# A change to a kernel

A Trainium2 kernel in raw Bass. Each change is traced through the code before it is run; then its result is given, and at the end why.

## The inputs

From the reference program:

~~~python
kernel_name = 'mk_metaformer_d1_conv_nhwc256_r4_3808c6'
~~~

The reference program's inputs, by name, type and shape:

~~~text
x: float32 [4, 32, 32, 64]
L0_conv_ln_g: float32 [64]
L0_conv_ln_b: float32 [64]
L0_conv_in_proj_w: float32 [256, 64]
L0_conv_conv_w: float32 [128, 4]
L0_conv_conv_b: float32 [128]
L0_conv_x_proj_w: float32 [36, 128]
L0_conv_dt_proj_w: float32 [128, 4]
L0_conv_dt_proj_b: float32 [128]
L0_conv_A_log: float32 [128, 16]
L0_conv_D: float32 [128]
L0_conv_out_proj_w: float32 [64, 128]
L0_conv_proj_w: float32 [64, 64]
L0_conv_proj_b: float32 [64]
L0_conv_skip_scale: float32 [1]
L0_ffn_gate_w: float32 [64, 8]
L0_ffn_gate_b: float32 [8]
L0_ffn_w1: float32 [8, 64, 256]
L0_ffn_b1: float32 [8, 256]
L0_ffn_w2: float32 [8, 256, 64]
L0_ffn_b2: float32 [8, 64]
~~~

## The kernel

This version passes the check below. Parts that the changes do not touch are left out, as marked.

~~~python
from contextlib import ExitStack
import concourse.bass as bass
from concourse import mybir
ALU = mybir.AluOpType
ACT = mybir.ActivationFunctionType
AX = mybir.AxisListType.X
F32 = mybir.dt.float32
BF16 = mybir.dt.bfloat16
I32 = mybir.dt.int32
P = 128
B, H, W, C = 4, 32, 32, 64
L = H * W
T = L // P
DI = 2 * C
N = 16
R = 4
TAPS = 4
HALF = 512
E, F = 8, 256
CAP = (B * L * 5 // 4 + E - 1) // E
ET = CAP // P
LN_C_EPS, LN_EPS = 1e-6, 1e-5
R_ONE, R_RES, R_PRB, R_ID, ROW = C, C + 1, 2 * C + 1, 2 * C + 2, 2 * C + 3
NOWHERE = 1 << 20
SENT = 16 * (T + 1)
class Chain:
    def __init__(self, eng, sem, turn, steps):
        self.eng, self.sem, self.base, self.steps, self.n = eng, sem, turn * steps, steps, 0
    def __call__(self, ins):
        self.n += 1
        assert self.n <= self.steps
        ins.then_inc(self.sem, 1)
        self.eng.wait_ge(self.sem, self.base + self.n)
    def end(self):
        assert self.n == self.steps, (self.n, self.steps)
def metaformer_layer(nc, x, ln_g, ln_b, in_proj_w, conv_w, conv_b, x_proj_w, dt_proj_w, dt_proj_b, A_log,
                     D, out_proj_w, proj_w, proj_b, skip_scale, gate_w, gate_b, w1, b1, w2, b2, out):
# ... lines 38 to 40 left out
    slots_dram = nc.dram_tensor("slots", (E * CAP, ROW), F32, kind="Internal").ap()
    with ExitStack() as ctx:
        def sb(name, shape, dt=F32):
            return ctx.enter_context(nc.sbuf_tensor(name, shape, dt))
        def sem(name):
            return ctx.enter_context(nc.semaphore(name))
        Bp = ctx.enter_context(nc.psum_tensor("Bp", [P, L], F32))
        Cp = ctx.enter_context(nc.psum_tensor("Cp", [P, L], F32))
        Yp = ctx.enter_context(nc.psum_tensor("Yp", [P, L], F32))
        M0 = ctx.enter_context(nc.psum_tensor("M0", [P, HALF], F32))
        M1 = ctx.enter_context(nc.psum_tensor("M1", [P, HALF], F32))
# ... lines 52 to 73 left out
        dtb = sb("dtb", [P, 1])
# ... lines 75 to 100 left out
        PW = sb("PW", [C + 1, C])
# ... lines 102 to 105 left out
        du = sb("du", [P, B, L])
# ... lines 107 to 115 left out
        tabs = sb("tabs", [P, L])
        trel = sb("trel", [P, L])
        te = sb("te", [P, L])
        dA = sb("dA", [P, 3, L])
        bx = sb("bx", [P, 2, L])
# ... lines 121 to 130 left out
        rows = sb("rows", [P, T, ROW])
# ... lines 132 to 136 left out
        before = sb("before", [P, E, T + 1], BF16)
# ... lines 138 to 140 left out
        def within(buf, start, *dims):
            size = 1
            for d in dims:
                size *= d
            flat = buf[:, :, :].rearrange("p a l -> p (a l)")[:, start:start + size]
            names = "abcd"[:len(dims)]
            if len(dims) == 1:
                return flat
            return flat.rearrange(f"p ({' '.join(names)}) -> p {' '.join(names)}",
                                  **{k: d for k, d in zip(names[1:], dims[1:])})
# ... lines 151 to 159 left out
        h1 = within(prod, 4 * CAP, 2, CAP)
        ye = within(dA, 0, 4, ET, C)
        yo = within(dA, 4 * ET * C, 2, ET, C)
        fin = within(dA, 2 * L, ET, C).bitcast(I32)
        x_first, x_rest = sem("x_first"), sem("x_rest")
        w_first, w_in, late_in = sem("w_first"), sem("w_in"), sem("late_in")
        pool_const, pool_init = sem("pool_const"), sem("pool_init")
        sel_done, taps_done = sem("sel_done"), sem("taps_done")
        conv_tr, conv_ev, w_fold, w_tr, w_ev, w_mm, w_ready, aneg_done, a_exp = map(
            sem, "conv_tr conv_ev w_fold w_tr w_ev w_mm w_ready aneg_done a_exp".split())
        n_sum, n_mean, n_xm, n_sq, n_var, n_rstd, n_z = map(sem, "n_sum n_mean n_xm n_sq n_var n_rstd n_z".split())
        (f_z, f_tr, f_top, f_mx, f_xcr, f_mz, f_zr, f_silu, f_gate, f_skx, f_bc, f_hi, f_rest, f_mid, f_lo, f_btr,
         f_parts, f_dt, f_am, f_ln, f_sq, f_less, f_high, f_pick, f_delta, f_du) = map(sem, (
             "f_z f_tr f_top f_mx f_xcr f_mz f_zr f_silu f_gate f_skx f_bc f_hi f_rest f_mid f_lo f_btr "
             "f_parts f_dt f_am f_ln f_sq f_less f_high f_pick f_delta f_du").split())
        s_B, s_mul, s_dA, s_scan, s_C, s_ccp, s_pD, s_pP, s_sum = map(sem, (
            "s_B s_mul s_dA s_scan s_C s_ccp s_pD s_pP s_sum").split())
        (b_yt, b_yg, b_op, b_y2, b_sum, b_xm, b_sq, b_var, b_n2, b_tr, b_n2T, b_pr, b_t1, b_sum3, b_sq3,
         b_var3, b_h3, b_tr3, b_h3T, b_gate, b_ld, b_ex, b_oh, b_pos, b_idx, b_pool, b_dve, b_dve2, b_dve3, b_sent) = map(sem, (
             "b_yt b_yg b_op b_y2 b_sum b_xm b_sq b_var b_n2 b_tr b_n2T b_pr b_t1 b_sum3 b_sq3 "
             "b_var3 b_h3 b_tr3 b_h3T b_gate b_ld b_ex b_oh b_pos b_idx b_pool b_dve b_dve2 b_dve3 b_sent").split())
        fill_done = sem("fill_done")
        e_in = [sem(f"e_in{e}") for e in range(E)]
        e_out = [sem(f"e_out{i}") for i in range(2)]
        e_zero, e_tr, e_xT, e_up, e_h0, e_h1, e_dn, e_y, e_yo, e_dve, e_diff = map(sem, (
            "e_zero e_tr e_xT e_up e_h0 e_h1 e_dn e_y e_yo e_dve e_diff").split())
        def at(buf, b):
            return buf[:, bass.ds(b, 1), :].rearrange("p b l -> p (b l)")
        def at_half(buf, b, q):
            return buf[:, bass.ds(b, 1), q * HALF:(q + 1) * HALF].rearrange("p b l -> p (b l)")
        def at_tiles(buf, b):
            return buf[:, bass.ds(b, 1), :, :].rearrange("p b t c -> p (b t) c")
        def over(col, n):
            return col.unsqueeze(2).broadcast_to([P, col.shape[1], n])
        def first(b):
            return isinstance(b, int) and b == 0
        def tiles(psum, n, k=T):
            return psum.rearrange("p (t c) -> p t c", t=k)[:, :, 0:n]
        HB = [slice(0, HALF), slice(HALF, L)]
        def bank(f, stage, q):
            if stage == "rows" or stage == "norm":
                return {"norm": (M0, M1), "rows": (M1,)}[stage][q][:, :]
            if not first(f):
                return (M1 if (stage, q) == ("conv", 0) else M0)[:, :]
            return {"conv": Yp, "gate": Cp, "step": Yp}[stage][:, HB[q]]
        def rows_psum(f):
            return bank(f, "rows", 0)[:, 0:T * 2 * N].rearrange("p (t r) -> p t r", t=T)
# ... lines 207 to 235 left out
        def _(pool):
# ... lines 237 to 256 left out
            po.iota(ids[:, :, :], pattern=[[L, B], [P, T]], base=0, channel_multiplier=1).then_inc(pool_init, 1)
            pool.wait_ge(pool_init, 4)
            pool.wait_ge(fill_done, 1)
            po.affine_select(out=ident[:, :], in_=ident[:, :], compare_op=ALU.not_equal, fill=1.0, base=0,
                             pattern=[[-1, P]], channel_multiplier=1)
# ... lines 262 to 267 left out
            for k in range(3):
                po.affine_select(out=sel1[:, :], in_=sel1[:, :], compare_op=ALU.not_equal, fill=1.0, base=-32 * k,
                                 pattern=[[-1, 2 * N]], channel_multiplier=1).then_inc(pool_const, 1)
                pool.wait_ge(pool_const, k + 1)
            po.tensor_copy(revc[:, :, :], revi[:, :, :]).then_inc(pool_const, 1)
            pool.wait_ge(pool_const, 4)
            pool.wait_ge(fill_done, 2)
            po.dma_start(slots_dram.rearrange("(k p) r -> p k r", p=P),
                         fill[:, :].unsqueeze(1).broadcast_to([P, E * ET, ROW])).then_inc(b_sent, 16)
            def rstd(link, s, var_sum, o):
                link(po.tensor_tensor(s[:, o, :], s[:, var_sum, :], invC[:, 0:T], ALU.mult))
                link(po.tensor_tensor(s[:, o + 1, :], s[:, o, :], eps5[:, :], ALU.add))
                link(po.tensor_tensor(s[:, o + 2, :], s[:, o + 1, :], mhalf[:, 0:T], ALU.pow))
            def input_norm(k, b0, b1):
                c, m = slice(b0 * T, b1 * T), (b1 - b0) * T
                z, xin = (buf[:, b0:b1].rearrange("p b t c -> p (b t) c") for buf in (fz, xs_in))
                pool.wait_ge(n_sum, k + 1)
                po.tensor_tensor(fs[:, 1, c], fs[:, 0, c], invC[:, 0:m], ALU.mult).then_inc(n_mean, 1)
                pool.wait_ge(n_mean, k + 1)
                po.tensor_tensor(z, xin, over(fs[:, 1, c], C), ALU.subtract).then_inc(n_xm, 1)
                pool.wait_ge(n_var, k + 1)
                link = Chain(pool, n_rstd, k, 3)
                link(po.tensor_tensor(fs[:, 3, c], fs[:, 2, c], in_scale[:, 0:m], ALU.mult))
                link(po.tensor_tensor(fs[:, 4, c], fs[:, 3, c], in_eps[:, 0:m], ALU.add))
                link(po.tensor_tensor(fs[:, 5, c], fs[:, 4, c], mhalf[:, 0:m], ALU.pow))
                link.end()
                if k == 1:
                    front(0, 13)
                po.tensor_tensor(z, z, over(fs[:, 5, c], C), ALU.mult).then_inc(n_z, 1)
            def scan(s, n):
                j = n // 2
                pool.wait_ge(s_ccp, 8 * s + j + 1)
                pool.wait_ge(s_scan, 16 * s + n + 1)
                if not (first(s) and j < 2):
                    pool.wait_ge(s_sum, 16 * s + n - 3)
                po.tensor_tensor(prod[:, 2 + j % 2, :], h[:, 1 + j % 2, :], csb[:, j % 2, :],
                                 ALU.mult).then_inc(s_pP, 1)
            def front(f, n):
                if n == 2:
                    if first(f):
                        pool.wait_ge(f_z, 1)
                        pool.wait_ge(w_fold, 1)
                    po.tensor_tensor(at_tiles(fz, f), at_tiles(fz, f), gskip[:, :].unsqueeze(1).broadcast_to([P, T, C]),
                                     ALU.mult)
                    pool.drain()
                    po.tensor_tensor(at_tiles(skx, f), at_tiles(fz, f), bskip[:, :].unsqueeze(1).broadcast_to([P, T, C]),
                                     ALU.add).then_inc(f_skx, 1)
                if n == 13:
                    pool.wait_ge(f_ln, f + 1)
                    po.tensor_tensor(tabs[:, :], yt_free[:, :], tabs[:, :], ALU.subtract).then_inc(f_less, 1)
                    po.tensor_tensor(trel[:, :], trel[:, :], at(du, f), ALU.add).then_inc(f_high, 1)
            def back(g, n):
                if n in (3, 8):
                    k = 0 if n == 3 else 1
                    pool.wait_ge((b_sum, b_sum3)[k], g + 1)
                    o = 10 * k
                    link = Chain(pool, b_pool, 2 * g + k, 4)
                    link(po.tensor_tensor(bs[:, o + 1, :], bs[:, o, :], invC[:, 0:T], ALU.mult))
                    src = (y2[:, :, :], rows[:, :, R_RES:R_RES + C])[k]
                    po.tensor_tensor(bxm[:, :, :], src, over(bs[:, o + 1, :], C), ALU.subtract).then_inc(b_xm, 1)
                    pool.wait_ge(b_xm, 2 * g + k + 1)
                    po.tensor_tensor((n2, rows)[k][:, :, 0:C], bxm[:, :, :], bxm[:, :, :],
                                     ALU.mult).then_inc((b_sq, b_sq3)[k], 1)
                    links[k] = link
                if n in (4, 9):
                    k = 0 if n == 4 else 1
                    o = 10 * k
                    pool.wait_ge((b_var, b_var3)[k], g + 1)
                    link = links[k]
                    rstd(link, bs, o + 2, o + 3)
                    link.end()
                    dst = (n2[:, :, 0:C], rows[:, :, 0:C])[k]
                    po.tensor_tensor(dst, bxm[:, :, :], over(bs[:, o + 5, :], C),
                                     ALU.mult).then_inc((b_n2, b_h3)[k], 1)
                if n == 16:
                    pool.wait_ge(b_idx, g + 1)
                    po.tensor_tensor(slot[:, :], chosen[:, :], zero[:, :], ALU.add)
                    pool.drain()
                    for t in range(T):
                        po.indirect_dma_start(slots_dram[:, :], bass.IndirectOffsetOnAxis(ap=slot[:, t:t + 1], axis=0),
                                              rows[:, t, :], None, bounds_check=last_slot,
                                              oob_is_err=False).then_inc(b_sent, 16)
                    po.dma_start(out_dram[bass.ds(g, 1)].rearrange("b p t c -> p (b t) c"),
                                 rows[:, :, R_RES:R_RES + C]).then_inc(b_sent, 16)
            links = [None, None]
            last_slot = po.to_reg(E * CAP - 1)
            input_norm(0, 0, 1)
            input_norm(1, 1, B)
            front(0, 2)
            def step(s, has_front, has_back):
                for n in range(16):
                    if has_back:
                        back(s - 1, n)
                    if has_front:
                        front(s + 1, n)
                    if n % 2:
                        scan(s, n)
                if has_back:
                    back(s - 1, 16)
            step(0, True, False)
            with pool.Fori(1, B - 1) as s:
                step(s, True, True)
            step(B - 1, False, True)
            for n in range(17):
                back(B - 1, n)
            pool.wait_ge(b_sent, 16 + SENT * B)
            for e in range(E):
                pool.wait_ge(e_yo, e + 1)
                for k in range(ET):
                    po.indirect_dma_start(out_rows, bass.IndirectOffsetOnAxis(
                        ap=xe[e][:, k, R_ID:R_ID + 1].bitcast(I32), axis=0), yo[:, e % 2, k, :], None,
                        bounds_check=B * L - 1, oob_is_err=False).then_inc(e_out[e % 2], 16)
            for i in range(2):
                pool.wait_ge(e_out[i], 16 * ET * len(range(i, E, 2)))
        @block.scalar
        def _(act):
            ac = nc.scalar
            def act_set():
                ac.preload_act_table_set("natural_log_exp_and_others")
            def front(f, n):
                if n == 0:
                    if first(f):
                        act.wait_ge(w_first, 16 * 5)
                    for q in range(2):
                        act.wait_ge(f_tr, 2 * f + q + 1)
                        ac.activation(xnT[0:C, 3 + q * HALF:3 + (q + 1) * HALF], bank(f, "norm", q)[0:C], ACT.Identity,
                                      bias=bcol[:, :], scale=gcol[:, :])
                        ac.activation(xnT[C:P, 2 + q * HALF:2 + (q + 1) * HALF], bank(f, "norm", q)[0:C],
                                      ACT.Identity, bias=bcol[:, :], scale=gcol[:, :]).then_inc(f_top, 1)
                if first(f):
                    if n in (3, 4):
                        q = n - 3
                        act.wait_ge(f_mx, q + 1)
                        ac.activation(u[:, 0, HB[q]], bank(f, "conv", q), ACT.Silu, bias=cb[:, :])
                        ins = ac.activation(yt_free[:, HB[q]], bank(f, "conv", q), ACT.Silu, bias=cb[:, :])
                        if q == 1:
                            ins.then_inc(f_silu, 1)
                    if n in (5, 6):
                        q = n - 5
                        act.wait_ge(f_mz, q + 1)
                        ins = ac.activation(sz[:, 0, HB[q]], bank(f, "gate", q), ACT.Silu)
                        if q == 1:
# ... lines 410 to 412 left out
                else:
                    if n in (3, 4):
                        q = n - 3
                        act.wait_ge(f_mx, 2 * f + q + 1)
                        ac.activation(at_half(u, f, q), bank(f, "conv", q), ACT.Identity, bias=cb[:, :]).then_inc(f_xcr, 1)
                    if n in (5, 6):
                        q = n - 5
                        act.wait_ge(f_mz, 2 * f + q + 1)
                        ac.activation(at_half(sz, f, q), M0[:, :], ACT.Copy).then_inc(f_zr, 1)
                    if n == 7:
                        act.drain()
                        ac.activation(yt_free[:, :], at(u, f), ACT.Silu)
                        ac.activation(at(u, f), at(u, f), ACT.Silu).then_inc(f_silu, 1)
                        ac.activation(at(sz, f), at(sz, f), ACT.Silu).then_inc(f_gate, 1)
                        act_set()
                if n == 9:
                    act.wait_ge(f_bc, f + 1)
                    ac.activation(bc[:, :, 0, :], rows_psum(f), ACT.Copy).then_inc(f_hi, 1)
                if n in (10, 11):
                    q = n - 10
                    act.wait_ge(f_dt, 2 * f + q + 1)
                    ac.activation(tabs[:, HB[q]], bank(f, "step", q), ACT.Abs, bias=dtb[:, :])
                    ac.activation(trel[:, HB[q]], bank(f, "step", q), ACT.Relu, bias=dtb[:, :]).then_inc(f_am, 1)
                if n == 11:
                    act.drain()
                    ac.activation(at(du, f), tabs[:, :], ACT.Exp, scale=-1.0)
                    act.drain()
                    ac.activation(yt_free[:, :], at(du, f), ACT.Copy, bias=1.0)
                if n == 12:
                    act.drain()
                    ac.activation(tabs[:, :], yt_free[:, :], ACT.Ln)
                    ac.activation(yt_free[:, :], yt_free[:, :], ACT.Copy, bias=-1.0).then_inc(f_ln, 1)
                    ac.activation(te[:, :], at(du, f), ACT.Square, scale=0.5 ** 0.5).then_inc(f_sq, 1)
                if n == 13:
                    act.wait_ge(f_btr, f + 1)
                    ac.activation(at(parts, f), M0b[0:96, :], ACT.Copy).then_inc(f_parts, 1)
            def decay(s, n):
                if n >= 3:
                    act.wait_ge(s_scan, 16 * s + n - 2)
                elif not first(s):
                    act.wait_ge(s_scan, 16 * s - (15 - n) % 3)
                ac.activation(dA[:, n % 3, :], delta[:, :], ACT.Exp, scale=aneg[:, n:n + 1]).then_inc(s_dA, 1)
            def scan(s, n):
                if n + 2 < 16:
                    decay(s, n + 2)
                if n % 2:
                    j = n // 2
                    act.wait_ge(s_C, 16 * s + n + 1)
                    if not (first(s) and j < 2):
                        act.wait_ge(s_pP, 8 * s + j - 1)
                    ac.activation(csb[:, j % 2, :], Cp[:, :], ACT.Copy).then_inc(s_ccp, 1)
            def back(g, n):
                if n in (5, 6, 10, 11):
                    k, q = n // 10, (n - 5) % 5
                    act.wait_ge((b_tr, b_tr3)[k], 2 * g + q + 1)
                    ac.activation(bT[:, HB[q]], M1[0:C + 1, :], ACT.Copy).then_inc((b_n2T, b_h3T)[k], 1)
                if n == 14:
                    act.wait_ge(b_ld, g + 1)
                    ac.activation(lex[:, :, :], ld[:, :, :], ACT.Exp).then_inc(b_ex, 1)
            ac.preload_act_table(ACT.Silu)
            def input_norm(k, b0, b1):
                act.wait_ge(n_xm, k + 1)
                ac.activation(squares[:, b0 * T:b1 * T, :], fz[:, b0:b1].rearrange("p b t c -> p (b t) c"),
                              ACT.Square).then_inc(n_sq, 1)
            input_norm(0, 0, 1)
            for n in range(8):
                front(0, n)
            act.wait_ge(w_in, 16 * 13)
            ac.activation(aneg[:, :], alog[:, :], ACT.Exp).then_inc(a_exp, 1)
            input_norm(1, 1, B)
            for n in range(8, 16):
                front(0, n)
            act.wait_ge(aneg_done, 1)
            def step(s, has_front, has_back):
                act.wait_ge(f_delta, s + 1)
                decay(s, 0)
                decay(s, 1)
                for n in range(16):
                    scan(s, n)
                    if has_back and n < 10:
                        back(s - 1, n)
                    if has_front:
                        front(s + 1, n)
                    if has_back and n >= 10:
                        back(s - 1, n)
# ... lines 498 to 503 left out
            def channels(e):
                act.wait_ge(e_tr, e + 1)
                if e >= 2:
                    act.wait_ge(e_up, 2 * (e - 1))
                ac.activation(xT[0:C, e % 2, :], Bp[0:C, 0:CAP], ACT.Copy).then_inc(e_xT, 1)
            channels(0)
            for e in range(E):
                act.wait_ge(e_up, 2 * e + 1)
                if e >= 2:
                    act.wait_ge(e_dn, e - 1)
                ac.activation(h0[:, e % 2, :], Cp[:, 0:CAP], ACT.Relu, bias=b1c[:, 2 * e:2 * e + 1]).then_inc(e_h0, 1)
                act.wait_ge(e_up, 2 * e + 2)
                ac.activation(h1[:, e % 2, :], Yp[:, 0:CAP], ACT.Relu,
                              bias=b1c[:, 2 * e + 1:2 * e + 2]).then_inc(e_h1, 1)
                if e + 1 < E:
                    channels(e + 1)
        @block.tensor
        def _(pe):
            te_ = nc.tensor
            idn = ident[:, :]
            def conv_weights():
                pe.wait_ge(w_first, 16 * 5)
                pe.wait_ge(pool_const, 4)
                te_.transpose(Cp[0:C, 256:384], wi[:, 1, :], idn)
                pe.wait_ge(taps_done, 1)
                te_.transpose(Cp[:, 0:128], taps[:, 0:2, :].rearrange("p k c -> p (k c)"), idn)
                te_.transpose(Cp[:, 128:256], taps[:, 2:4, :].rearrange("p k c -> p (k c)"), idn).then_inc(conv_tr, 1)
            def other_weights():
                te_.transpose(Bp[:, 384:416], xbc[:, :], ident[0:2 * N, 0:2 * N])
                te_.transpose(Bp[0:R, 512:640], dtw[:, :], idn)
                te_.transpose(Bp[:, 640:704], wo[:, :], ident[0:C, 0:C])
                te_.transpose(Bp[0:C, 704:768], pw[:, :], ident[0:C, 0:C])
                te_.transpose(Bp[:, 768:784], b1r[:, :], ident[0:2 * E, 0:2 * E]).then_inc(w_tr, 1)
            def weight_products():
                pe.wait_ge(w_ev, 1)
                te_.matmul(Bp[:, 0:P], xdt[:, :], dtwT[:, :], start=True, stop=True)
                te_.matmul(Bp[0:C + 1, 784:784 + C], gfold[:, :], pwT[:, :], start=True, stop=False)
                te_.matmul(Bp[0:C + 1, 784:784 + C], last1[:, :], pb[:, :], start=False, stop=True).then_inc(w_mm, 1)
                pe.wait_ge(w_ready, 1)
            def front(f, n):
                if n == 0:
                    pe.wait_ge(f_z, f + 1)
                    if not first(f):
                        pe.wait_ge(f_parts, f)
                    for q in range(2):
                        for t in range(4):
                            ins = te_.transpose(bank(f, "norm", q)[0:C + 1, t * P:(t + 1) * P], zt[:, 4 * q + t, :],
                                                idn)
                        ins.then_inc(f_tr, 1)
                if n in (2, 3):
                    q = n - 2
                    pe.wait_ge(f_top, 2 * f + q + 1)
                    if q == 1 and not (isinstance(f, int) and f <= 1):
                        pe.wait_ge(b_y2, f - 1)
                    if first(f):
                        pe.wait_ge(conv_ev, 1)
                    dst = bank(f, "conv", q)
                    te_.matmul(dst, tapA[:, :], xnT[:, q * HALF:(q + 1) * HALF], start=True, stop=False)
                    te_.matmul(dst, tapB[:, :], xnT[:, 2 + q * HALF:2 + (q + 1) * HALF], start=False,
                               stop=True).then_inc(f_mx, 1)
                if n in (4, 5):
                    q = n - 4
                    if not first(f):
                        pe.wait_ge((f_xcr, f_zr)[q], 2 * f - q)
                    te_.matmul(bank(f, "gate", q), wzT[:, :], xnT[0:C, 3 + q * HALF:3 + (q + 1) * HALF], start=True,
                               stop=True).then_inc(f_mz, 1)
                if n in (9, 10):
                    q = n - 9
                    if not first(f):
                        if q == 0:
                            pe.wait_ge(f_zr, 2 * f)
                        else:
                            pe.wait_ge(f_am, 2 * f + 1)
                    te_.matmul(bank(f, "step", q), wdt[:, :], at_half(u, f, q), start=True, stop=True).then_inc(f_dt, 1)
                if n == 8:
                    pe.wait_ge(f_silu, f + 1)
                    if not (isinstance(f, int) and f <= 1):
                        pe.wait_ge(b_t1, f - 1)
                    for t in range(T):
                        ins = te_.matmul(bank(f, "rows", 0)[:, t * 2 * N:(t + 1) * 2 * N], yt_free[:, t * P:(t + 1) * P], bcT[:, :],
                                         start=True, stop=True)
                    ins.then_inc(f_bc, 1)
                if n == 12:
                    pe.wait_ge(f_lo, f + 1)
                    pe.wait_ge(f_am, 2 * f + 2)
                    for t in range(T):
                        ins = te_.transpose(M0b[0:96, t * P:(t + 1) * P],
                                            bc[:, t, :, :].rearrange("p k r -> p (k r)"), identb[:, :])
                    ins.then_inc(f_btr, 1)
            def spread(dst, row, s, done):
                for q in range(2):
                    ins = te_.matmul(dst[:, HB[q]], sel[:, row, :], at_half(parts, s, q), start=True, stop=True)
                ins.then_inc(done, 1)
            def add_state(s, n):
                j = n // 2
                pe.wait_ge((s_pD, s_pP)[n % 2], 8 * s + j + 1)
                if n == 0 and not first(s):
                    pe.wait_ge(b_yt, s)
                for q in range(2):
                    ins = te_.matmul(Yp[:, HB[q]], idn, prod[:, 2 * (n % 2) + j % 2, HB[q]], start=(n == 0),
                                     stop=(n == 15), skip_group_check=True)
                ins.then_inc(s_sum, 1)
            def spread_B(s, n):
                pe.wait_ge(s_mul, 16 * s + n)
                spread(Bp, n, s, s_B)
            def spreads(s, n):
                if n + 2 < 16:
                    spread_B(s, n + 2)
                if n + 1 < 16:
                    pe.wait_ge((s_pD, s_ccp)[n % 2], 8 * s + n // 2 + 1)
                    spread(Cp, N + n + 1, s, s_C)
            def back(g, n):
                if n == 1:
                    pe.wait_ge(b_yg, g + 1)
                    for t in range(T):
                        ins = te_.matmul(M0[:, t * C:(t + 1) * C], yt[:, t * P:(t + 1) * P], woT[:, :], start=True,
                                         stop=True)
                    ins.then_inc(b_op, 1)
                if n in (4, 5, 10, 11):
                    k, q = n // 10, (n - 4) % 6
                    if q == 0:
                        pe.wait_ge((b_n2, b_h3)[k], g + 1)
                        pe.wait_ge((b_y2, b_t1)[k], g + 1)
                    else:
                        pe.wait_ge((b_n2T, b_h3T)[k], 2 * g + 1)
                    src = (n2, rows)[k]
                    for t in range(4):
                        ins = te_.transpose(M1[0:C + 1, t * P:(t + 1) * P], src[:, 4 * q + t, 0:C + 1], idn)
                    ins.then_inc((b_tr, b_tr3)[k], 1)
                if n == 6:
                    pe.wait_ge(b_n2T, 2 * g + 2)
                    for t in range(T):
                        ins = te_.matmul(M1[:, t * C:(t + 1) * C], bT[:, t * P:(t + 1) * P], PW[:, :], start=True,
                                         stop=True)
                    ins.then_inc(b_pr, 1)
                if n == 12:
                    pe.wait_ge(late_in, 16 * 5)
                    pe.wait_ge(b_h3T, 2 * g + 2)
                    for t in range(T):
                        ins = te_.matmul(M1[:, t * E:(t + 1) * E], bT[:, t * P:(t + 1) * P], gw[:, :], start=True,
                                         stop=True)
                    ins.then_inc(b_gate, 1)
                if n == 14:
                    pe.wait_ge(b_oh, g + 1)
                    te_.matmul(M1[:, T * E:2 * T * E], tri[:, :], oh[:, :, 1:T + 1], start=True, stop=False,
                               skip_group_check=True)
                    te_.matmul(M1[:, T * E:2 * T * E], ones[:, :], before[:, :, 0:T], start=False, stop=True,
                               skip_group_check=True).then_inc(b_pos, 1)
            conv_weights()
            for n in range(7):
                front(0, n)
            pe.wait_ge(w_fold, 1)
            other_weights()
            weight_products()
            for n in range(8, 13):
                front(0, n)
            pe.wait_ge(sel_done, 1)
            sums = [[], [0], []] + [[n - 2] for n in range(3, 12)] + [[], [10], [11], [12]]
            def step(s, has_front, has_back):
                pe.wait_ge(f_parts, s + 1)
                if has_back:
                    pe.wait_ge(s_mul, 16 * s)
                spread(Bp, 0, s, s_B)
                if has_back:
                    pe.wait_ge(s_ccp, 8 * s)
                spread(Cp, N, s, s_C)
                if has_back:
                    add_state(s - 1, 13)
                    add_state(s - 1, 14)
                spread_B(s, 1)
                if has_back:
                    add_state(s - 1, 15)
                for n in range(16):
                    for m in sums[n]:
                        add_state(s, m)
                    if has_front:
                        front(s + 1, n)
                    if has_front and n == 1:
                        pe.wait_ge(f_top, 2 * s + 3)
                    if has_front and n == 4:
                        pe.wait_ge(f_xcr, 2 * s + 1)
                    if has_front and n == 10:
                        pe.wait_ge(f_rest, s + 2)
                    if has_back:
                        back(s - 1, n)
                    spreads(s, n)
                if has_back:
                    back(s - 1, 16)
# ... lines 692 to 699 left out
            def turn(e):
                pe.wait_ge(e_in[e], 16)
                if e:
                    pe.wait_ge(e_xT, e)
                for k in range(ET):
                    ins = te_.transpose(Bp[0:C, k * P:(k + 1) * P], xe[e][:, k, 0:C], idn)
                ins.then_inc(e_tr, 1)
            def up(e):
                pe.wait_ge(e_xT, e + 1)
                for k, dst in enumerate((Cp, Yp)):
                    if e:
                        pe.wait_ge((e_h0, e_h1)[k], e)
                    for c in (slice(0, HALF), slice(HALF, CAP)):
                        ins = te_.matmul(dst[:, c], w1s[:, e, k * P:(k + 1) * P], xT[:, e % 2, c], start=True,
                                         stop=True)
                    ins.then_inc(e_up, 1)
            def down(e):
                pe.wait_ge(e_h0, e + 1)
                pe.wait_ge(e_h1, e + 1)
                if e >= 2:
                    pe.wait_ge(e_y, e - 1)
                for k in range(ET):
                    for i, hid in enumerate((h0, h1)):
                        ins = te_.matmul((M0, M1)[e % 2][:, k * C:(k + 1) * C], hid[:, e % 2, k * P:(k + 1) * P],
                                         w2s[:, e, i, :], start=(i == 0), stop=(i == 1))
                ins.then_inc(e_dn, 1)
# ... lines 726 to 738 left out
        def _(dve):
            ve = nc.vector
            X = mybir.AxisListType.X
            def input_sum(k, c):
                dve.wait_ge((x_first, x_rest)[k], 16)
                ve.reduce_sum(fs[:, 0, c], xs_in[:, :, :, :].rearrange("p b t c -> p (b t) c")[:, c, :],
                              X).then_inc(n_sum, 1)
            def input_squares(k, c):
                dve.wait_ge(n_sq, k + 1)
                ve.reduce_sum(fs[:, 2, c], squares[:, c, :], X).then_inc(n_var, 1)
            def normed_tiles(f):
                dve.wait_ge(n_z, 1 if first(f) else 2)
                ve.tensor_copy(zt[:, :, 0:C], at_tiles(fz, f)).then_inc(f_z, 1)
            def front(f, n):
                if n == 9:
                    dve.wait_ge(f_hi, f + 1)
                    ve.tensor_tensor(rest[:, :, :], rows_psum(f), bc[:, :, 0, :], ALU.subtract).then_inc(f_rest, 1)
                    dve.wait_ge(f_rest, f + 1)
                    ve.tensor_copy(bc[:, :, 1, :], rest[:, :, :]).then_inc(f_mid, 1)
                    dve.wait_ge(f_mid, f + 1)
                    ve.tensor_tensor(bc[:, :, 2, :], rest[:, :, :], bc[:, :, 1, :], ALU.subtract).then_inc(f_lo, 1)
                if n == 14:
                    dve.wait_ge(f_less, f + 1)
                    dve.wait_ge(f_sq, f + 1)
                    ve.tensor_scalar(small[:, :], at(du, f), 2.0 ** -10, None, ALU.is_lt)
                    dve.drain()
                    ve.copy_predicated(tabs[:, :], small[:, :], te[:, :]).then_inc(f_pick, 1)
                if n == 15:
                    dve.wait_ge(f_pick, f + 1)
                    dve.wait_ge(f_high, f + 1)
                    if not first(f):
                        dve.wait_ge(s_dA, 16 * f)
                    ve.tensor_tensor(delta[:, :], trel[:, :], tabs[:, :], ALU.subtract).then_inc(f_delta, 1)
                    dve.wait_ge(f_delta, f + 1)
                    ve.tensor_tensor(at(du, f), delta[:, :], at(u, f), ALU.mult).then_inc(f_du, 1)
            def drive(s, n):
                dve.wait_ge(s_B, 16 * s + n + 1)
                ve.tensor_tensor(bx[:, n % 2, :], Bp[:, :], at(du, s), ALU.mult).then_inc(s_mul, 1)
            def scan(s, n):
                j, own = n // 2, n % 2 == 0
                hb = h[:, 0 if own else 1 + j % 2, :]
                if not own and not (first(s) and j < 2):
                    dve.wait_ge(s_pP, 8 * s + j - 1)
                dve.wait_ge(s_mul, 16 * s + n + 1)
                dve.wait_ge(s_dA, 16 * s + n + 1)
                ve.tensor_tensor_scan(hb, dA[:, n % 3, :], bx[:, n % 2, :], 0.0, ALU.mult, ALU.add).then_inc(s_scan, 1)
                if n + 1 < 16:
                    drive(s, n + 1)
                if own:
                    dve.wait_ge(s_scan, 16 * s + n + 1)
                    dve.wait_ge(s_C, 16 * s + n + 1)
                    if not (first(s) and j < 2):
                        dve.wait_ge(s_sum, 16 * s + n - 3)
                    ve.tensor_tensor(prod[:, j % 2, :], Cp[:, :], hb, ALU.mult).then_inc(s_pD, 1)
            def back(g, n):
                if n == 0:
                    dve.wait_ge(s_sum, 16 * g + 16)
                    ve.scalar_tensor_tensor(yt[:, :], at(u, g), Dcol[:, :], Yp[:, :], ALU.mult,
                                            ALU.add).then_inc(b_yt, 1)
                    dve.wait_ge(b_yt, g + 1)
                    dve.wait_ge(f_gate, g + 1)
                    ve.tensor_tensor(yt[:, :], yt[:, :], at(sz, g), ALU.mult).then_inc(b_yg, 1)
                if n == 2:
                    dve.wait_ge(b_op, g + 1)
                    dve.wait_ge(f_skx, g + 1)
                    ve.tensor_tensor(y2[:, :, :], tiles(M0[:, :], C), at_tiles(skx, g), ALU.add).then_inc(b_y2, 1)
                    dve.wait_ge(b_y2, g + 1)
                    ve.reduce_sum(bs[:, 0, :], y2[:, :, :], X).then_inc(b_sum, 1)
                if n in (3, 8):
                    k = n // 8
                    dve.wait_ge((b_sq, b_sq3)[k], g + 1)
                    ve.reduce_sum(bs[:, 10 * k + 2, :], (n2, rows)[k][:, :, 0:C], X).then_inc((b_var, b_var3)[k], 1)
                if n == 7:
                    dve.wait_ge(b_pr, g + 1)
                    dve.wait_ge(b_sent, 16 + SENT * g)
                    t1 = rows[:, :, R_RES:R_RES + C]
                    ve.tensor_tensor(t1, tiles(M1[:, :], C), at_tiles(xs_in, g), ALU.add).then_inc(b_t1, 1)
                    dve.wait_ge(b_t1, g + 1)
                    ve.reduce_sum(bs[:, 10, :], t1, X).then_inc(b_sum3, 1)
                if n == 13:
                    link = Chain(dve, b_dve, g, 3)
                    lg = tiles(M1[:, 0:T * E], E)
                    dve.wait_ge(b_gate, g + 1)
                    link(ve.tensor_reduce(bs[:, 20, :], lg, X, ALU.max))
                    ve.tensor_tensor(ld[:, :, :], lg, over(bs[:, 20, :], E), ALU.subtract).then_inc(b_ld, 1)
                    dve.wait_ge(b_ld, g + 1)
                    link(ve.scalar_tensor_tensor(lrev[:, :, :], ld[:, :, :], 0.0, revc[:, :, :], ALU.is_equal,
                                                 ALU.mult))
# ... lines 827 to 831 left out
                    ve.tensor_tensor_scan(before[:, :, :].rearrange("p e t -> p (e t)"),
                                          resets[:, :, :].rearrange("p e t -> p (e t)"),
                                          oh[:, :, :].rearrange("p e t -> p (e t)"), 0.0, ALU.mult,
                                          ALU.add).then_inc(b_oh, 1)
                    dve.wait_ge(b_oh, g + 1)
                    link(ve.tensor_copy(oh[:, :, 0:1], before[:, :, T:T + 1]))
                    link.end()
                if n == 15:
                    dve.wait_ge(b_ex, g + 1)
                    link = Chain(dve, b_dve3, g, 7)
                    link(ve.reduce_sum(bs[:, 22, :], lex[:, :, :], X))
# ... lines 843 to 845 left out
                    link(ve.tensor_scalar(bs[:, 23, :], bs[:, 21, :], -float(CAP), float(E * CAP), ALU.mult, ALU.add))
                    dve.wait_ge(b_pos, g + 1)
                    link(ve.tensor_tensor(lpo[:, :, :], M1[:, T * E:2 * T * E].rearrange("p (e t) -> p t e", e=E),
                                          oh[:, :, 1:T + 1].rearrange("p e t -> p t e"), ALU.mult))
# ... lines 850 to 853 left out
                    link.end()
                    ve.tensor_tensor(chosen[:, :], bs[:, 26, :], bs[:, 25, :], ALU.add).then_inc(b_idx, 1)
            one, rest_of_x = slice(0, T), slice(T, B * T)
            ve.memset(w1s[C:P, :, :], 0.0)
# ... lines 858 to 873 left out
            ve.tensor_scalar(gskip[:, :], gskip[:, :], skcol[:, :], None, ALU.mult)
            ve.tensor_scalar(bskip[:, :], bskip[:, :], skcol[:, :], None, ALU.mult).then_inc(w_fold, 1)
            input_sum(1, rest_of_x)
            dve.wait_ge(w_tr, 1)
            for dst, src in ((bcT[:, :], Bp[:, 384:416]), (dtwT[:, :], Bp[0:R, 512:640]), (woT[:, :], Bp[:, 640:704]),
                             (pwT[:, :], Bp[0:C, 704:768]), (b1c[:, :], Bp[:, 768:784])):
                ins = ve.tensor_copy(dst, src)
            ins.then_inc(w_ev, 1)
            dve.wait_ge(w_mm, 1)
            ve.tensor_copy(wdt[:, :], Bp[:, 0:P])
            ve.tensor_copy(PW[:, :], Bp[0:C + 1, 784:784 + C]).then_inc(w_ready, 1)
            ve.tensor_copy(sel[:, :, :], sel1[:, :].unsqueeze(2).broadcast_to([96, 2 * N, P])).then_inc(sel_done, 1)
            dve.wait_ge(a_exp, 1)
            ve.tensor_scalar(aneg[:, :], aneg[:, :], -1.0, None, ALU.mult).then_inc(aneg_done, 1)
            input_squares(1, rest_of_x)
            for n in range(4, 16):
                front(0, n)
            def step(s, has_front, has_back):
                dve.wait_ge(f_du, s + 1)
                drive(s, 0)
                if has_front:
                    normed_tiles(s + 1)
                for n in range(16):
                    scan(s, n)
                    if has_back:
                        back(s - 1, n)
                    if has_front:
                        front(s + 1, n)
                if has_back:
                    back(s - 1, 16)
# ... lines 904 to 911 left out
            for e in range(E):
# ... lines 913 to 915 left out
                ve.tensor_tensor(y, tiles((M0, M1)[e % 2][:, 0:ET * C], C, ET),
                                 b2s[:, e, :].unsqueeze(1).broadcast_to([P, ET, C]), ALU.add).then_inc(e_y, 1)
                dve.wait_ge(e_y, e + 1)
                link(ve.tensor_tensor(y, y, xe[e][:, :, R_PRB:R_PRB + 1].broadcast_to([P, ET, C]), ALU.mult))
                ve.tensor_tensor(diff, y, y, ALU.subtract).then_inc(e_diff, 1)
                ve.tensor_scalar(cl, y, 1e4, -1e4, ALU.min, ALU.max)
                link(ve.tensor_tensor(ok, y, y, ALU.is_equal))
# ... lines 923 to 926 left out
                if e >= 2:
                    dve.wait_ge(e_out[e % 2], 16 * ET * (e // 2))
                ve.tensor_tensor(yo[:, e % 2], cl, xe[e][:, :, R_RES:R_RES + C], ALU.add).then_inc(e_yo, 1)
                link(ve.tensor_copy(ok[:, 0:1, 0:1], cl[:, 0:1, 0:1]))
                link.end()
_INS = ['x', 'L0_conv_ln_g', 'L0_conv_ln_b', 'L0_conv_in_proj_w', 'L0_conv_conv_w', 'L0_conv_conv_b',
# ... lines 933 to 935 left out
_OUTS = [((4, 32, 32, 64), 'float32')]
def kernel(**inputs):
# ... lines 938 to 943 left out
    for name in _INS:
        a = _np.ascontiguousarray(inputs[name])
        arrays[f"in_{name}_dram"] = a
        args.append(nc.dram_tensor(f"in_{name}_dram", a.shape, _mybir.dt.from_np(a.dtype), kind="ExternalInput").ap())
    for i, (shape, dtype) in enumerate(_OUTS):
        dt = _mybir.dt.from_np(_np.dtype(dtype))
        args.append(nc.dram_tensor(f"out_{i}_dram", shape, dt, kind="ExternalOutput").ap())
# ... lines 951 to 955 left out
~~~

## The check

Each version is built for the chip and then run in the instruction-level simulator with its race detector on. The run must end, and the outputs must be finite and agree with the reference within bounds. A version can fail by a data race, a semaphore race, a deadlock, NaN or inf, wrong values, a read of memory that it has not written, or a refusal by the build. The simulator fills memory that was never written with NaN and refuses most reads of bytes that still belong to an earlier tile.

## Change 1, to the kernel above

~~~diff
--- before.py
+++ after.py
@@ -22,7 +22,7 @@
 LN_C_EPS, LN_EPS = 1e-6, 1e-5
 R_ONE, R_RES, R_PRB, R_ID, ROW = C, C + 1, 2 * C + 1, 2 * C + 2, 2 * C + 3
 NOWHERE = 1 << 20
-SENT = 16 * (T + 1)
+SENT = 16 * T
 class Chain:
     def __init__(self, eng, sem, turn, steps):
         self.eng, self.sem, self.base, self.steps, self.n = eng, sem, turn * steps, steps, 0
@@ -169,15 +169,15 @@
             sem, "conv_tr conv_ev w_fold w_tr w_ev w_mm w_ready aneg_done a_exp".split())
         n_sum, n_mean, n_xm, n_sq, n_var, n_rstd, n_z = map(sem, "n_sum n_mean n_xm n_sq n_var n_rstd n_z".split())
         (f_z, f_tr, f_top, f_mx, f_xcr, f_mz, f_zr, f_silu, f_gate, f_skx, f_bc, f_hi, f_rest, f_mid, f_lo, f_btr,
-         f_parts, f_dt, f_am, f_ln, f_sq, f_less, f_high, f_pick, f_delta, f_du) = map(sem, (
+         f_parts, f_dt, f_am, f_exp, f_one, f_ln, f_sq, f_less, f_high, f_pick, f_delta, f_du) = map(sem, (
              "f_z f_tr f_top f_mx f_xcr f_mz f_zr f_silu f_gate f_skx f_bc f_hi f_rest f_mid f_lo f_btr "
-             "f_parts f_dt f_am f_ln f_sq f_less f_high f_pick f_delta f_du").split())
+             "f_parts f_dt f_am f_exp f_one f_ln f_sq f_less f_high f_pick f_delta f_du").split())
         s_B, s_mul, s_dA, s_scan, s_C, s_ccp, s_pD, s_pP, s_sum = map(sem, (
             "s_B s_mul s_dA s_scan s_C s_ccp s_pD s_pP s_sum").split())
         (b_yt, b_yg, b_op, b_y2, b_sum, b_xm, b_sq, b_var, b_n2, b_tr, b_n2T, b_pr, b_t1, b_sum3, b_sq3,
-         b_var3, b_h3, b_tr3, b_h3T, b_gate, b_ld, b_ex, b_oh, b_pos, b_idx, b_pool, b_dve, b_dve2, b_dve3, b_sent) = map(sem, (
+         b_var3, b_h3, b_tr3, b_h3T, b_gate, b_ld, b_ex, b_oh, b_pos, b_idx, b_pool, b_dve, b_dve2, b_dve3, b_res, b_sent) = map(sem, (
              "b_yt b_yg b_op b_y2 b_sum b_xm b_sq b_var b_n2 b_tr b_n2T b_pr b_t1 b_sum3 b_sq3 "
-             "b_var3 b_h3 b_tr3 b_h3T b_gate b_ld b_ex b_oh b_pos b_idx b_pool b_dve b_dve2 b_dve3 b_sent").split())
+             "b_var3 b_h3 b_tr3 b_h3T b_gate b_ld b_ex b_oh b_pos b_idx b_pool b_dve b_dve2 b_dve3 b_res b_sent").split())
         fill_done = sem("fill_done")
         e_in = [sem(f"e_in{e}") for e in range(E)]
         e_out = [sem(f"e_out{i}") for i in range(2)]
@@ -291,8 +291,6 @@
                 link(po.tensor_tensor(fs[:, 4, c], fs[:, 3, c], in_eps[:, 0:m], ALU.add))
                 link(po.tensor_tensor(fs[:, 5, c], fs[:, 4, c], mhalf[:, 0:m], ALU.pow))
                 link.end()
-                if k == 1:
-                    front(0, 13)
                 po.tensor_tensor(z, z, over(fs[:, 5, c], C), ALU.mult).then_inc(n_z, 1)
             def scan(s, n):
                 j = n // 2
@@ -348,7 +346,7 @@
                                               rows[:, t, :], None, bounds_check=last_slot,
                                               oob_is_err=False).then_inc(b_sent, 16)
                     po.dma_start(out_dram[bass.ds(g, 1)].rearrange("b p t c -> p (b t) c"),
-                                 rows[:, :, R_RES:R_RES + C]).then_inc(b_sent, 16)
+                                 rows[:, :, R_RES:R_RES + C]).then_inc(b_res, 16)
             links = [None, None]
             last_slot = po.to_reg(E * CAP - 1)
             input_norm(0, 0, 1)
@@ -370,7 +368,7 @@
             step(B - 1, False, True)
             for n in range(17):
                 back(B - 1, n)
-            pool.wait_ge(b_sent, 16 + SENT * B)
+            pool.wait_ge(b_res, 16 * B)
             for e in range(E):
                 pool.wait_ge(e_yo, e + 1)
                 for k in range(ET):
@@ -425,20 +423,30 @@
                         ac.activation(at(u, f), at(u, f), ACT.Silu).then_inc(f_silu, 1)
                         ac.activation(at(sz, f), at(sz, f), ACT.Silu).then_inc(f_gate, 1)
                         act_set()
-                if n == 9:
+                if n == 9 and not first(f) or n == 11.5:
                     act.wait_ge(f_bc, f + 1)
                     ac.activation(bc[:, :, 0, :], rows_psum(f), ACT.Copy).then_inc(f_hi, 1)
-                if n in (10, 11):
+                if first(f) and n in (10, 11):
+                    act.wait_ge(f_dt, n - 9)
+                    ac.activation(tabs[:, HB[n - 10]], bank(f, "step", n - 10), ACT.Abs, bias=dtb[:, :])
+                if first(f) and n == 11:
+                    act.drain()
+                    ac.activation(at(du, f), tabs[:, :], ACT.Exp, scale=-1.0).then_inc(f_exp, 1)
+                if first(f) and n == 12:
+                    act.wait_ge(f_one, 1)
+                    ac.activation(tabs[:, :], bx[:, 0, :], ACT.Ln).then_inc(f_ln, 1)
+                    ac.activation(te[:, :], at(du, f), ACT.Square, scale=0.5 ** 0.5).then_inc(f_sq, 1)
+                if not first(f) and n in (10, 11):
                     q = n - 10
                     act.wait_ge(f_dt, 2 * f + q + 1)
                     ac.activation(tabs[:, HB[q]], bank(f, "step", q), ACT.Abs, bias=dtb[:, :])
                     ac.activation(trel[:, HB[q]], bank(f, "step", q), ACT.Relu, bias=dtb[:, :]).then_inc(f_am, 1)
-                if n == 11:
+                if not first(f) and n == 11:
                     act.drain()
                     ac.activation(at(du, f), tabs[:, :], ACT.Exp, scale=-1.0)
                     act.drain()
                     ac.activation(yt_free[:, :], at(du, f), ACT.Copy, bias=1.0)
-                if n == 12:
+                if not first(f) and n == 12:
                     act.drain()
                     ac.activation(tabs[:, :], yt_free[:, :], ACT.Ln)
                     ac.activation(yt_free[:, :], yt_free[:, :], ACT.Copy, bias=-1.0).then_inc(f_ln, 1)
@@ -480,7 +488,7 @@
             act.wait_ge(w_in, 16 * 13)
             ac.activation(aneg[:, :], alog[:, :], ACT.Exp).then_inc(a_exp, 1)
             input_norm(1, 1, B)
-            for n in range(8, 16):
+            for n in (10, 11, 11.5, 12, 13):
                 front(0, n)
             act.wait_ge(aneg_done, 1)
             def step(s, has_front, has_back):
@@ -569,11 +577,13 @@
                                stop=True).then_inc(f_mz, 1)
                 if n in (9, 10):
                     q = n - 9
-                    if not first(f):
+                    if first(f):
+                        pe.wait_ge(f_silu, f + 1)
+                    else:
                         if q == 0:
                             pe.wait_ge(f_zr, 2 * f)
                         else:
-                            pe.wait_ge(f_am, 2 * f + 1)
+                            pe.wait_ge(f_am, 2 * f - 1)
                     te_.matmul(bank(f, "step", q), wdt[:, :], at_half(u, f, q), start=True, stop=True).then_inc(f_dt, 1)
                 if n == 8:
                     pe.wait_ge(f_silu, f + 1)
@@ -585,7 +595,8 @@
                     ins.then_inc(f_bc, 1)
                 if n == 12:
                     pe.wait_ge(f_lo, f + 1)
-                    pe.wait_ge(f_am, 2 * f + 2)
+                    if not first(f):
+                        pe.wait_ge(f_am, 2 * f)
                     for t in range(T):
                         ins = te_.transpose(M0b[0:96, t * P:(t + 1) * P],
                                             bc[:, t, :, :].rearrange("p k r -> p (k r)"), identb[:, :])
@@ -655,7 +666,7 @@
             pe.wait_ge(w_fold, 1)
             other_weights()
             weight_products()
-            for n in range(8, 13):
+            for n in (9, 10, 8, 12):
                 front(0, n)
             pe.wait_ge(sel_done, 1)
             sums = [[], [0], []] + [[n - 2] for n in range(3, 12)] + [[], [10], [11], [12]]
@@ -758,6 +769,9 @@
                     dve.wait_ge(f_mid, f + 1)
                     ve.tensor_tensor(bc[:, :, 2, :], rest[:, :, :], bc[:, :, 1, :], ALU.subtract).then_inc(f_lo, 1)
                 if n == 14:
+                    if first(f):
+                        dve.wait_ge(f_ln, 1)
+                        ve.tensor_tensor(tabs[:, :], bx[:, 1, :], tabs[:, :], ALU.subtract).then_inc(f_less, 1)
                     dve.wait_ge(f_less, f + 1)
                     dve.wait_ge(f_sq, f + 1)
                     ve.tensor_scalar(small[:, :], at(du, f), 2.0 ** -10, None, ALU.is_lt)
@@ -811,6 +825,8 @@
                 if n == 7:
                     dve.wait_ge(b_pr, g + 1)
                     dve.wait_ge(b_sent, 16 + SENT * g)
+                    if not first(g):
+                        dve.wait_ge(b_res, 16 * g)
                     t1 = rows[:, :, R_RES:R_RES + C]
                     ve.tensor_tensor(t1, tiles(M1[:, :], C), at_tiles(xs_in, g), ALU.add).then_inc(b_t1, 1)
                     dve.wait_ge(b_t1, g + 1)
@@ -885,8 +901,17 @@
             ve.tensor_copy(sel[:, :, :], sel1[:, :].unsqueeze(2).broadcast_to([96, 2 * N, P])).then_inc(sel_done, 1)
             dve.wait_ge(a_exp, 1)
             ve.tensor_scalar(aneg[:, :], aneg[:, :], -1.0, None, ALU.mult).then_inc(aneg_done, 1)
+            for q in range(2):
+                dve.wait_ge(f_dt, q + 1)
+                ve.tensor_scalar(trel[:, HB[q]], bank(0, "step", q), dtb[:, :], 0.0, ALU.add, ALU.max)
             input_squares(1, rest_of_x)
-            for n in range(4, 16):
+            dve.wait_ge(f_exp, 1)
+            ve.tensor_scalar(bx[:, 0, :], at(du, 0), 1.0, None, ALU.add).then_inc(f_one, 1)
+            dve.wait_ge(f_one, 1)
+            ve.tensor_scalar(bx[:, 1, :], bx[:, 0, :], -1.0, None, ALU.add)
+            ve.tensor_tensor(trel[:, :], trel[:, :], at(du, 0), ALU.add).then_inc(f_high, 1)
+            dve.wait_ge(f_high, 1)
+            for n in (9, 14, 15):
                 front(0, n)
             def step(s, has_front, has_back):
                 dve.wait_ge(f_du, s + 1)
~~~

### Trace

1. The diff, hunk by hunk.
 - `SENT` goes from 16*9 = 144 to 16*8 = 128.
 - Semaphores `f_exp`, `f_one`, `b_res` are added.
 - Pool loses `front(0, 13)`, so `f_less` and `f_high` lose their first pool increment.
 - The store of `rows` to `out_dram` now increments `b_res`, and the pool's wait before the output scatters becomes `b_res >= 64`.
 - Scalar: a first-image path with no Relu, no `yt_free` rewrite and no `f_am`. It runs Ln on `bx[:, 0]`, and the `bc` copy moves to n = 11.5. Prologue order is 10, 11, 11.5, 12, 13.
 - Tensor: prologue order is 9, 10, 8, 12, a `f_silu` wait is added, and `f_am` thresholds drop by 2.
 - Vector: it computes `trel` from `Yp`, `bx[:, 0]`, `bx[:, 1]`, `f_high` and `f_less` for image 0. It also waits on `b_res` at n == 7.

2. Counts of `b_sent`. The fill gives 16 and each image's eight scatters give 128. For g=0 the vector wait is 16, for g=1 it is 144, for g=3 it is 400; each equals everything issued before it. The scatters of image g follow `pool.wait_ge(b_idx, g + 1)`, and `b_idx` comes after vector n == 7 of the same g. No later increment can therefore fill that wait. The full multiple of 16 is awaited, as the Trainium skill's DMA page requires.

3. Counts of `b_res`. Waits are 16*g: 0, 16, 32, 48. `back` is never called with integer 0, since `step(0, True, False)` has no back part; trip s=1 waits for 0, which is met at once. For g=1 the store of image 0 must land before `t1` overwrites the residual columns, and 16 states exactly that. The next store is issued only after `b_idx` of g=1.

4. Does that wait still order the output scatters? They overwrite `out_dram`, written by four stores, and `b_res >= 64` covers all four. The slot scatters are no longer awaited there, but `e_yo` follows the loads of `xe`. The wait in front of those loads is in left-out lines. If it names `SENT`, it follows the constant; an overlay of `xe` on `rows` cannot be read from the print.

5. Tensor prologue. n=9 waits `f_silu >= 1`; by then the scalar engine has finished reading both `Yp` halves and written `u`. It writes `Yp` banks 0 and 1, with `f_dt` 1 and 2. `wdt` is ready through `w_ready`. n=8 writes `M1`, whose earlier norm data was read before `f_top`, hence before `f_silu`. n=12 waits `f_lo >= 1` and writes `M0`, also long read.

6. `f_am` from image 1 on. Image 0 adds nothing. Image 1 waits 2*1-1 = 1 between its two `M0` products and 2 at n=12, matching its two Relu increments. Image 3 waits 5 and 6, matching increments five and six. The visible waits agree.

7. Scalar prologue. n=10 and 11 write `tabs` after `f_dt` 1 and 2. A drain stands before Exp reads `tabs`, and Exp increments `f_exp`. n=11.5 waits `f_bc >= 1`, then increments `f_hi`. n=12 waits `f_one`; the vector engine raised that only after `f_exp`, so `du` is complete and `tabs` may be overwritten. No loop over `range(16)` reaches 11.5, and for later images `n == 9 and not first(f)` runs the copy once. Lines 410 to 412 are left out; whether a table preload sits at an n no longer called is unseen.

8. Vector prologue. `trel` halves are written after `f_dt`. `dtb` is visible here: the vector engine waited `a_exp`, which the scalar engine raises after all thirteen `w_in` loads. The operand forms, a `[P, 1]` scalar with ADD and an immediate with MAX, are legal, with PSUM as the one tensor input. `bx[:, 0]` is followed by `dve.wait_ge(f_one, 1)`, so its reader is safe. That same completion covers the earlier `trel` writes. `f_high` is awaited before n=9, which covers `bx[:, 1]` too.

9. Vector n=14 for image 0: `dve.wait_ge(f_ln, 1)`, then `tabs = bx1 - tabs`. This is ((1+e)-1) - ln(1+e), the value formerly made from `yt_free`. `f_less` is awaited before the predicated copy, and `f_sq` before `du` is later overwritten. `delta` reads `trel` after `f_high`. The arithmetic is unchanged.

10. Is `bx` overwritten early? `drive(0, 0)` writes `bx[:, 0]` on the vector engine after it has awaited `f_ln`, so Ln has finished reading. `squares` may overlay another buffer in left-out lines.

11. Two engines now increment `f_less` and `f_high`. Could the pool satisfy the vector's wait for 1? Pool n=13 for image 1 needs `f_ln >= 2`. That needs scalar `step(0)`, which starts with `act.wait_ge(f_delta, 1)`, raised after both vector waits. The two increments are ordered.

12. Deadlock trial. Vector blocks on `f_dt` (tensor, needing `w_ready` and `f_silu`, both earlier), then `n_sq` 2 (scalar, needing `n_xm` 2 and the already issued `n_sum` 2), then `f_exp`. Scalar blocks on `f_dt`, `f_bc`, then `f_one`, which vector gives before asking for `f_hi`. Tensor n=12 needs `f_lo` from vector n=9, and scalar n=13 comes after. There is no cycle.

13. Concurrent reading of `Yp`. Scalar Abs and vector `tensor_scalar` both wait only `f_dt` and read the same bank and all quadrants. No wait orders one against the other. The Trainium skill's PSUM page says any two engines on one bank and quadrant collide, reads against reads included. Do timings keep them apart? Scalar first squares 1536 columns behind the pool's subtraction, while vector first does the 4096-column `sel` copy; overlap is possible, not certain. Neither access is a write, so an ordinary race test over bytes finds nothing; only a bank test that counts two reads would object.

14. Later writers of `Yp`: `add_state(0, 0)` needs `s_pD` from the vector engine and follows `f_parts >= 1` from the scalar engine. Both reads are finished by then. `trel` and `tabs` are rewritten for image 1 only after `f_delta >= 1`.

15. Weighing. Counts, values and waits all close on the printed lines. The riskiest new access is the vector read of `bank(0, "step", q)` beside the scalar Abs. For data it is closed by `dve.wait_ge(f_dt, q + 1)`, while its bank sharing stays open as read against read. The `bx` reuse is closed by `dve.wait_ge(f_ln, 1)`. The forecast is a pass, with a PSUM bank conflict as the chief alternative.

Verdict before the run: it passes the check (chance of passing: 66 in 100).

### Result

The version failed with a data race.

~~~text
PsumBankConflict: PSUM bank conflict (core 0): Activation READ(Yp) and the earlier DVE READ(Yp) both use PSUM bank 4, partitions 0-31, and nothing orders them: the earlier instruction is DVE instruction #27 and engine Activation is only synchronized with DVE instructions through #24.
Prior Instruction I-2198 : DVE TensorScalarPtr wait:S[f_dt]>=1 out=[dt.float32@trel_set:[[1024, 128], [1, 512]]] in=[dt.float32@Yp_set:[[1024, 128], [1, 512]], dt.float32@dtb_set:[[1, 128], [1, 1]], 0] op0=AluOpType.add reverse0=False op1=AluOpType.max reverse1=False apply_transpose=False is_tensor_scalar_addr=False is_scalar_tensor_tensor=False is_tensor_tensor_scan=False negate_second_output=False 
Current Instruction I-642 : ACT Activation wait:S[f_dt]>=1 out=[dt.float32@tabs_set:[[1024, 128], [1, 512]]] in=[dt.float32@Yp_set:[[1024, 128], [1, 512]], dt.float32@dtb_set:[[1, 128], [1, 1]], 1, 0] func=ActivationFunctionType.Abs 
~~~

## Trying a fix

Step 13 found this fault: the earlier DVE read I-2198 (#27) and Activation's Abs I-642 share Yp bank 4, and both wait only `f_dt >= 1`. Activation knows DVE only through #24. A repair must order both halves; Exp's existing `f_exp` already follows both Abs reads.

~~~diff
--- before.py
+++ after.py
@@ -902,9 +902,9 @@
             dve.wait_ge(a_exp, 1)
             ve.tensor_scalar(aneg[:, :], aneg[:, :], -1.0, None, ALU.mult).then_inc(aneg_done, 1)
+            input_squares(1, rest_of_x)
+            dve.wait_ge(f_exp, 1)
             for q in range(2):
                 dve.wait_ge(f_dt, q + 1)
                 ve.tensor_scalar(trel[:, HB[q]], bank(0, "step", q), dtb[:, :], 0.0, ALU.add, ALU.max)
-            input_squares(1, rest_of_x)
-            dve.wait_ge(f_exp, 1)
             ve.tensor_scalar(bx[:, 0, :], at(du, 0), 1.0, None, ALU.add).then_inc(f_one, 1)
             dve.wait_ge(f_one, 1)
~~~

`f_exp` comes from Exp, which stands behind a drain after both Abs reads, so both vector reads of Yp now follow them. The `trel` writes still precede the `f_one` completion that guards the `trel` addition. No count changes, and Exp waits for nothing the moved loop supplies, so no cycle arises. The remaining risk is a hidden fault in left-out lines, such as a wait on `b_sent` or an overlay of `rows`. Chance of passing: 85 in 100.

The patched version passed the check.

The run confirms that ordering the two readers removes the reported conflict; the patched version was not run on a chip. The patch cures it but adds more order than needed: each half waits for both Abs reads and Exp. It gives up the overlap of the first half's vector read with the second Abs, and of both vector reads with Exp. An increment on each Abs, awaited by the vector engine before its read of that half, would order each half separately.

## Why change 1 failed

The deciding rule is in the Trainium skill's PSUM page: two engines that access one bank and quadrant at the same time collide, a ScalarE read against a VectorE read included. In the passing kernel Abs and Relu both ran on the scalar queue, so one engine did both reads.

On a chip, reads that overlap would end in an error status and wrong data.

The trace in hindsight. Step 13 reached the exact pair and the rule, then asked whether "timings keep them apart" and left open whether the check would have more than "an ordinary race test over bytes". The check asks whether anything orders the accesses, so setting the `sel` copy against 1536 squared columns cannot close the question.

Step 15 carried this over: "its bank sharing stays open as read against read", yet the forecast was a pass. Once step 13 had found no wait between the two readers, that was enough to forecast a failure by a PSUM bank conflict. Step 15's claim that "Counts, values and waits all close" contradicts step 13. The recounted `b_sent`, `b_res` and `f_am` values hold.

To carry over. When a change moves one of two reads of the same PSUM bank and quadrant to another engine, look for a wait, or a chain of waits, that orders one reader after the other; a shared wait on the matmul that filled the bank does not order them, and read against read counts as a conflict.
